# A change to a kernel

A Trainium2 kernel in Tile for eight cores. Each change is traced through the code before it is run; then its result is given, and at the end why.

## The inputs

From the reference program:

~~~python
kernel_name = 'mk_conv_preact_d1_conv_nhwc256_868303'
_drawn_inputs = setup_float32
def setup_float32(seed: int = 0):
    np.random.seed(seed)
    _w = jnp.asarray
    def _rec_inputs():
        import jax
        import jax.numpy as jnp
        _gk = jax.random.key(0)
        x = 7.22e-05 + 1 * jax.random.normal(jax.random.fold_in(_gk, 1), (32, 32, 32, 256), jnp.float32)
        return x
    x = _rec_inputs()
    def _L0_conv_setup():
        import jax, jax.numpy as jnp
        import numpy as np
        C = 256
        key = jax.random.key(0)
        ks = jax.random.split(key, 9)
        B, H, W = (32, 32, 32)
        s = C ** (-0.5)
        inputs = jax.random.normal(ks[0], (B, H, W, C), jnp.float32)
        Wq = jax.random.normal(ks[1], (C, C), jnp.float32) * s
        Wk = jax.random.normal(ks[2], (C, C), jnp.float32) * s
        Wv = jax.random.normal(ks[3], (C, C), jnp.float32) * s
        Wo = jax.random.normal(ks[4], (C, C), jnp.float32) * s
        bq = jnp.zeros((C,), jnp.float32)
        bk = jnp.zeros((C,), jnp.float32)
        bv = jnp.zeros((C,), jnp.float32)
        bo = jnp.zeros((C,), jnp.float32)
        return {'inputs': inputs, 'Wq': Wq, 'bq': bq, 'Wk': Wk, 'bk': bk, 'Wv': Wv, 'bv': bv, 'Wo': Wo, 'bo': bo}
    _L0_conv_all = _L0_conv_setup()
    _L0_conv_in = {k: v for k, v in _L0_conv_all.items() if k in ('Wq', 'bq', 'Wk', 'bk', 'Wv', 'bv', 'Wo', 'bo', )}
    del _L0_conv_all
    return {
        "x": x,
        "L0_conv_Wq": _L0_conv_in["Wq"],
        "L0_conv_bq": _L0_conv_in["bq"],
        "L0_conv_Wk": _L0_conv_in["Wk"],
        "L0_conv_bk": _L0_conv_in["bk"],
        "L0_conv_Wv": _L0_conv_in["Wv"],
        "L0_conv_bv": _L0_conv_in["bv"],
        "L0_conv_Wo": _L0_conv_in["Wo"],
        "L0_conv_bo": _L0_conv_in["bo"],
    }
def setup_float32(seed=0):
    import zlib
    import numpy as np
    out = dict(_drawn_inputs(seed))
    spreads = {'L0_conv_bq': (0.0, 0.8),
     'L0_conv_bk': (0.0, 0.8),
     'L0_conv_bv': (0.0, 0.1),
     'L0_conv_bo': (0.0, 0.1)}
    factors = {}
    for name, (base, spread) in spreads.items():
        noise = np.random.default_rng([zlib.crc32(name.encode()), seed]).standard_normal(out[name].shape)
        drawn = base * np.exp(spread * noise) if base else spread * noise
        out[name] = jnp.asarray(drawn.astype(out[name].dtype))
    for name, factor in factors.items():
        out[name] = (out[name] * factor).astype(out[name].dtype)
    return out
def setup_inputs():
    return {k: jnp.asarray(v).astype(jnp.bfloat16) for k, v in setup_float32(0).items()}
~~~

## The kernel

This version passes the check below.

~~~python
from contextlib import ExitStack
import concourse.bass as bass
import concourse.tile as tile
from concourse import mybir
from concourse.kernels.custom_comms import collective
from concourse.libnrt import (
    PhysicalAddress,
    get_dma_mask_from_physical,
    logical_to_physical_core_id,
)
F32 = mybir.dt.float32
BF16 = mybir.dt.bfloat16
ALU = mybir.AluOpType
ACT = mybir.ActivationFunctionType
ET = mybir.EngineType
N_CORES = 8
B = 4
C = 256
T = 1024
VW = 264
QT = 256
NU = B * T // QT
DEN_LO, DEN_HI = 1e-25, 1e25
PIECES = [(b, j, 4) for b in range(B - 1) for j in (0, 4)][:-1] + [
    (B - 2, 4, 2), (B - 2, 6, 2), (B - 1, 0, 2), (B - 1, 2, 2)] + [(B - 1, j, 1) for j in range(4, 8)]
SOLO = len(PIECES) - 7
def input_shard_spec():
    return {"x": (("core_a", "core_b", "hbm"), None, None, None)}
def _phys(arm, rank):
    base = arm.logical - arm.logical % 8
    return logical_to_physical_core_id(base + rank, arm.node_id_4 & 1, trn_type="TRN2")
def kernel(tc, ins, outs):
    nc = tc.nc
    x, out = ins["x"], outs[0]
    x_rows = x[:, :, :, :].rearrange("b h w c -> b (h w) c")
    x_d = x_rows.rearrange("b (j p) c -> b p j c", p=128)
    out_d = out[:, :, :, :].rearrange("b h w c -> b (h w) c").rearrange(
        "(r b) (j p) c -> b p r j c", b=B, p=128)
    with ExitStack() as es:
        const = es.enter_context(tc.sbuf_pool(name="const", bufs=1))
        big = es.enter_context(tc.sbuf_pool(name="big", bufs=1))
        work = es.enter_context(tc.sbuf_pool(name="work", bufs=2))
        ppool = es.enter_context(tc.sbuf_pool(name="ppool", bufs=3))
        small = es.enter_context(tc.sbuf_pool(name="small", bufs=4))
        ps_s = es.enter_context(tc.psum_pool(name="ps_s", bufs=2))
        ps_o = es.enter_context(tc.psum_pool(name="ps_o", bufs=2))
        ps_p = es.enter_context(tc.psum_pool(name="ps_p", bufs=2))
        xn = [big.tile([128, 8, C], BF16, name=f"xn{b}") for b in range(B)]
        xT = [big.tile([128, 2, T], BF16, name=f"xT{b}") for b in range(B)]
        wq = const.tile([128, 2, C], BF16, name="wq")
        wk = const.tile([128, 2, C], BF16, name="wk")
        wv = const.tile([128, 2, C], BF16, name="wv")
        wo = const.tile([128, 2, C], BF16, name="wo")
        bqc = const.tile([128, 2], BF16, name="bqc")
        bvc = const.tile([128, 2], BF16, name="bvc")
        bor = const.tile([1, C], BF16, name="bor")
        for i in range(4):
            nc.sync.dma_start(out=xn[0][:, 2 * i:2 * i + 2, :], in_=x_d[0][:, 2 * i:2 * i + 2, :])
        for t, nm in ((wq, "L0_conv_Wq"), (wk, "L0_conv_Wk"), (wv, "L0_conv_Wv"), (wo, "L0_conv_Wo")):
            nc.sync.dma_start(out=t[:], in_=ins[nm][:, :].rearrange("(k p) c -> p k c", p=128))
        with nc.allow_non_contiguous_dma(reason="256 bias values, one per partition"):
            nc.scalar.dma_start(out=bqc[:], in_=ins["L0_conv_bq"][:].rearrange("(e p) -> p e", p=128))
            nc.scalar.dma_start(out=bvc[:], in_=ins["L0_conv_bv"][:].rearrange("(e p) -> p e", p=128))
        nc.scalar.dma_start(out=bor[:], in_=ins["L0_conv_bo"][None, :])
        for b in range(1, B):
            nc.sync.dma_start_transpose(out=xT[b][:], in_=x_rows[b])
        for b in range(1, B):
            nc.sync.dma_start(out=xn[b][:], in_=x_d[b])
        es.enter_context(tc.manual_schedule(engines={ET.PE, ET.DVE, ET.Activation, ET.Pool}))
        warm = const.tile([128, 128], BF16, name="warm")
        nc.vector.memset(warm[:], 0.0)
        ident = const.tile([128, 128], BF16, name="ident")
        nc.gpsimd.memset(ident[:], 1.0)
        nc.gpsimd.affine_select(out=ident[:], in_=ident[:], pattern=[[-1, 128]], base=0,
                                channel_multiplier=1, compare_op=ALU.is_equal, fill=0.0)
        gmat = const.tile([128, 16, 8], F32, name="gmat")
        nc.gpsimd.memset(gmat[:], 1.0 / 8.0)
        nc.gpsimd.affine_select(out=gmat[:], in_=gmat[:], pattern=[[-8, 16], [0, 8]], base=0,
                                channel_multiplier=1, compare_op=ALU.is_ge, fill=0.0)
        nc.gpsimd.affine_select(out=gmat[:], in_=gmat[:], pattern=[[8, 16], [0, 8]], base=7,
                                channel_multiplier=-1, compare_op=ALU.is_ge, fill=0.0)
        gmat0 = const.tile([128, 16, 8], F32, name="gmat0")
        nc.gpsimd.tensor_scalar(gmat0[:], gmat[:], 1.0 / T, None, ALU.mult)
        ones = const.tile([128, 128], BF16, name="ones")
        nc.vector.memset(ones[:], 1.0)
        mhalf = const.tile([128, 2], F32, name="mhalf")
        nc.vector.memset(mhalf[:], -0.5)
        vt = [big.tile([128, 8, VW], BF16, name=f"vt{i}") for i in range(2)]
        for v in vt:
            nc.vector.memset(v[:, :, C:C + 1], 1.0)
        mm = const.tile([128, 2, C], BF16, name="mm")
        wp = const.tile([128, 2, C], BF16, name="wp")
        ucol = const.tile([128, 2], F32, name="ucol")
        bb = const.tile([128, C], F32, name="bb")
        bvs = const.tile([128, 2, 128], BF16, name="bvs")
        wT = {}
        def evac(eng, out, in_):
            (nc.scalar.copy if eng is nc.scalar else eng.tensor_copy)(out=out, in_=in_)
        def w_transpose(nm, w, eng):
            t = const.tile([128, 2, C], BF16, name=f"w{nm}T")
            pt = ps_o.tile([128, 2, C], BF16, name="pt", tag="o")
            for e in range(2):
                for k in range(2):
                    nc.tensor.transpose(pt[:, e, k * 128:(k + 1) * 128],
                                        w[:, k, e * 128:(e + 1) * 128], ident[:])
            evac(eng, t[:], pt[:])
            wT[nm] = t
        def w_product(dst, lt, rt, engs):
            for c in range(2):
                pm = ps_o.tile([128, C], F32, name="pm", tag="o")
                for e in range(2):
                    nc.tensor.matmul(pm[:], lhsT=lt[:, e, c * 128:(c + 1) * 128],
                                     rhs=rt[:, e, :], start=(e == 0), stop=(e == 1))
                evac(engs[c], dst[:, c, :], pm[:])
        def u_col():
            pu = ps_o.tile([128, 2], F32, name="pu", tag="o")
            for c in range(2):
                for e in range(2):
                    nc.tensor.matmul(pu[:, c:c + 1], lhsT=wT["k"][:, e, c * 128:(c + 1) * 128],
                                     rhs=bqc[:, e:e + 1], start=(e == 0), stop=(e == 1))
            nc.vector.tensor_copy(out=ucol[:], in_=pu[:])
        def b_row():
            pbb = ps_o.tile([128, C], F32, name="pbb", tag="o")
            for e in range(2):
                nc.tensor.matmul(pbb[:], lhsT=bvs[:, e, :], rhs=wo[:, e, :], start=(e == 0), stop=False)
            nc.tensor.matmul(pbb[:], lhsT=ones[0:1, :], rhs=bor[:], start=False, stop=True)
            nc.vector.tensor_copy(out=bb[:], in_=pbb[:])
        def group(pg, mv, mat):
            nc.tensor.matmul(pg.rearrange("p a b -> p (a b)"), lhsT=mat[:].rearrange("p a b -> p (a b)"),
                             rhs=mv[:].rearrange("p a b -> p (a b)"), start=True, stop=True)
            msq = small.tile([128, 2], F32, name="msq")
            g = small.tile([128, 2], F32, name="g")
            nc.vector.tensor_copy(out=g[:], in_=pg[:, :, 0])
            var = small.tile([128, 2], F32, name="var")
            nc.vector.tensor_scalar(var[:], pg[:, :, 1], 1e-5, None, ALU.add)
            nc.vector.tensor_tensor(msq[:], g[:], g[:], ALU.mult)
            for k in range(2):
                nc.vector.tensor_scalar(var[:, k:k + 1], var[:, k:k + 1], msq[:, k:k + 1], 1e-5,
                                        ALU.subtract, ALU.max)
            rstd = small.tile([128, 2], F32, name="rstd")
            nc.gpsimd.tensor_tensor(rstd[:], var[:], mhalf[:], ALU.pow)
            return g, rstd
        def normalise(b, g, rstd, cols, k, src=None):
            nc.vector.tensor_scalar(xT[b][:, k, cols], (src or xT[b][:, k, :])[:, cols], g[:, k:k + 1], rstd[:, k:k + 1],
                                    ALU.subtract, ALU.mult)
        halves = [slice(0, 512), slice(512, 1024)]
        stats = {}
        def norm_stats(b, k):
            if k == 0:
                stats[b] = small.tile([128, 2, 2, 6], F32, name="st"), small.tile([128, 2, 2], F32, name="mv")
            st, mv = stats[b]
            for h in range(2):
                nc.vector.bn_stats(out=st[:, k, h, :], in_=xT[b][:, k, halves[h]])
            nc.vector.bn_aggr(out=mv[:, k, :], in_=st[:, k, :, :].rearrange("p a b -> p (a b)"))
            if k:
                sq = small.tile([128, 2], F32, name="sq")
                nc.vector.tensor_tensor(sq[:], mv[:, :, 0], mv[:, :, 0], ALU.mult)
                nc.vector.tensor_tensor(mv[:, :, 1], mv[:, :, 1], sq[:], ALU.add)
        def norm_apply(b):
            pg = ps_p.tile([128, 2, 2], F32, name="pg", tag="p")
            g, rstd = group(pg[:], stats[b][1], gmat)
            for k in range(2):
                normalise(b, g, rstd, slice(0, T), k)
        tT = {}
        def proj_t(b, i, p=None):
            h, c = divmod(i, 2)
            if i == 0:
                tT[b] = work.tile([128, 2, T], BF16, name="tT")
            t = tT[b]
            cols = halves[h]
            if p is None:
                p = ps_p.tile([128, 512], F32, name="pt2", tag="p")[:]
            for k in range(2):
                nc.tensor.matmul(p, lhsT=mm[:, k, c * 128:(c + 1) * 128],
                                 rhs=xT[b][:, k, cols], start=(k == 0), stop=(k == 1))
            if c and b == 0:
                nc.vector.tensor_scalar(t[:, c, cols], p, ucol[:, c:c + 1], None, ALU.add)
            else:
                nc.scalar.activation(out=t[:, c, cols], in_=p, func=ACT.Identity, bias=ucol[:, c:c + 1])
        def proj_v(b, jj):
            v = vt[b % 2]
            p = ps_p.tile([128, 2, C], F32, name="pv", tag="p")
            for i in range(2):
                j = 2 * jj + i
                for k in range(2):
                    nc.tensor.matmul(p[:, i, :], lhsT=xT[b][:, k, j * 128:(j + 1) * 128],
                                     rhs=wp[:, k, :], start=(k == 0), stop=(k == 1))
            nc.vector.tensor_tensor(v[:, 2 * jj:2 * jj + 2, 0:C], p[:],
                                    bb[:].unsqueeze(1).broadcast_to([128, 2, C]), ALU.add)
        pT = {}
        def scores(u, mp):
            b, q = divmod(u, B)
            if mp == 0:
                pT[u] = ppool.tile([128, 8, QT], BF16, name="pT")
            p = ps_s.tile([128, 4, QT], F32, name="ps", tag="ps")
            for i in range(4):
                m = 4 * mp + i
                for k in range(2):
                    nc.tensor.matmul(p[:, i, :], lhsT=xT[b][:, k, m * 128:(m + 1) * 128],
                                     rhs=tT[b][:, k, q * QT:(q + 1) * QT],
                                     start=(k == 0), stop=(k == 1))
            nc.scalar.activation(out=pT[u][:, 4 * mp:4 * mp + 4, :], in_=p[:], func=ACT.Exp, scale=1.0 / 16.0)
        recv = [big.tile([128, 7, nj, C], BF16, name=f"recv{i}") for i, (_, _, nj) in enumerate(PIECES)]
        y = [big.tile([128, nj, C], BF16, name=f"y{i}") for i, (_, _, nj) in enumerate(PIECES)]
        y_at = {8 * b + j + d: (i, d) for i, (b, j, nj) in enumerate(PIECES) for d in range(nj)}
        rinv = const.tile([128, 2 * NU], F32, name="rinv")
        def attend(u, i):
            b, q = divmod(u, B)
            p = ps_o.tile([128, C + 1], F32, name="po", tag="o")
            for m in range(8):
                nc.tensor.matmul(p[:], lhsT=pT[u][:, m, i * 128:(i + 1) * 128],
                                 rhs=vt[b % 2][:, m, 0:C + 1], start=(m == 0), stop=(m == 7))
            n = 2 * u + i
            piece, d = y_at[n]
            r = rinv[:, n:n + 1]
            nc.vector.reciprocal(out=r, in_=p[:, C:C + 1])
            nc.vector.scalar_tensor_tensor(y[piece][:, d, :], p[:, 0:C], r, xn[b][:, 2 * q + i, :],
                                           ALU.mult, ALU.add)
            if d == PIECES[piece][2] - 1:
                ship(piece)
        flag = const.tile([128, 1], BF16, name="flag")
        flags = const.tile([128, N_CORES, 1], BF16, name="flags")
        unsafe = const.tile([1, 1], mybir.dt.int32, name="unsafe")
        def check_send():
            kept = const.tile([128, 2 * NU], F32, name="kept")
            same = const.tile([128, 2 * NU], F32, name="same")
            nc.vector.tensor_scalar(kept[:], rinv[:], 1.0 / DEN_HI, 1.0 / DEN_LO, ALU.max, ALU.min)
            with nc.allow_low_precision("counts up to 32"):
                nc.vector.scalar_tensor_tensor(same[:], kept[:], 1.0, rinv[:], ALU.mult, ALU.is_equal,
                                               accum_out=flag[:])
            cc = state["cc"]
            cc.remote_dma_broadcast_einops(flags[:], flag[:], remote_sem=cc.sems[-1], repeat="R p f -> S p R f")
        def check_recv():
            cc = state["cc"]
            cc.wait_inc(cc.sems[-1], 16, acquire=[flags[:]])
            pf = ps_o.tile([1, N_CORES], F32, name="pf", tag="o")
            nc.tensor.matmul(pf[:], lhsT=ones[:, 0:1], rhs=flags[:, :, 0], start=True, stop=True)
            count = small.tile([1, 1], F32, name="count")
            nc.vector.reduce_sum(out=count[:], in_=pf[:], axis=mybir.AxisListType.X)
            nc.vector.tensor_scalar(unsafe[:], count[:], float(N_CORES * 128 * 2 * NU), None, ALU.not_equal)
            return nc.values_load(unsafe[0:1, 0:1])
        y_all = nc.dram_tensor("y_all", [B * T, C], BF16)
        g_all = nc.dram_tensor("g_all", [N_CORES * B * T, C], BF16)
        def exact():
            for b in range(B):
                for i in range(4):
                    proj_t(b, i)
                for i in range(4):
                    proj_v(b, i)
                with tc.For_i(0, 8) as n:
                    p = ps_s.tile([128, 2, 512], F32, name="ps", tag="ps")
                    for h in range(2):
                        for k in range(2):
                            nc.tensor.matmul(p[:, h, :], lhsT=tT[b][:, k, bass.ds(n * 128, 128)],
                                             rhs=xT[b][:, k, h * 512:(h + 1) * 512],
                                             start=(k == 0), stop=(k == 1))
                    top = small.tile([128, 1], F32, name="top")
                    nc.vector.reduce_max(out=top[:], in_=p[:], axis=mybir.AxisListType.XY)
                    nc.vector.tensor_scalar(top[:], top[:], -1.0 / 16.0, None, ALU.mult)
                    pp = ppool.tile([128, 8, QT], BF16, name="pT")
                    nc.scalar.activation(out=pp[:, 0:4, :], in_=p[:].rearrange("p (a b) c -> p a (b c)", a=2)
                                         .rearrange("p a (b c) -> p (a b) c", c=QT),
                                         func=ACT.Exp, bias=top[:], scale=1.0 / 16.0)
                    row = pp[:].rearrange("p a b -> p (a b)")
                    pt = ps_p.tile([128, T], BF16, name="px", tag="p")
                    for m in range(8):
                        nc.tensor.transpose(pt[:, m * 128:(m + 1) * 128], row[:, m * 128:(m + 1) * 128], ident[:])
                    nc.vector.tensor_copy(out=row[:, T:2 * T], in_=pt[:])
                    po = ps_o.tile([128, C + 1], F32, name="po", tag="o")
                    for m in range(8):
                        nc.tensor.matmul(po[:], lhsT=row[:, T + m * 128:T + (m + 1) * 128],
                                         rhs=vt[b % 2][:, m, 0:C + 1], start=(m == 0), stop=(m == 7))
                    r = small.tile([128, 1], F32, name="r")
                    nc.vector.reciprocal(out=r[:], in_=po[:, C:C + 1])
                    yy = small.tile([128, C], BF16, name="yy")
                    nc.vector.scalar_tensor_tensor(yy[:], po[:, 0:C], r[:], xn[b][:, bass.ds(n, 1), :].rearrange("p a c -> p (a c)"), ALU.mult, ALU.add)
                    nc.gpsimd.dma_start(out=y_all[bass.ds(n * 128 + 8 * b * 128, 128), :], in_=yy[:])
            collective(tc, "AllGather", ALU.bypass, groups, [y_all[:, :]], [g_all[:, :]])
            nc.gpsimd.dma_start(out=out[:, :, :, :].rearrange("b h w c -> (b h w) c"), in_=g_all[:, :])
        groups = [list(range(N_CORES))]
        near, far = range(1, 4), range(4, 8)
        state = {"stack": ExitStack()}
        def ship(i):
            if i == 0:
                state["cc"] = state["stack"].enter_context(tc.collective(
                    replica_groups=groups, shared_outs=[r[:] for r in recv] + [flags[:]],
                    sems=2 * len(PIECES) - SOLO + 2))
            cc = state["cc"]
            b, j, nj = PIECES[i]
            sem = {r: cc.sems[i if i < SOLO else 2 * i - SOLO + (r in far)] for r in range(1, 8)}
            for arm in tc.SwitchCoreId([ET.Pool, ET.SP], n=256):
                rank = arm.logical % 8
                if rank:
                    dst = _phys(arm, 0)
                    pa = PhysicalAddress.from_phys(dst, node_id=arm.node_id_4)
                    cc.remote_dma(recv[i][:, rank - 1, :, :].rearrange("p a b -> p (a b)"),
                                  y[i][:].rearrange("p a b -> p (a b)"),
                                  remote_sem=sem[rank], local_sem=cc.sems[-2], pid=pa.pnc, routing_id=pa.rid,
                                  dma_engine_mask=get_dma_mask_from_physical(arm.pa.phys, dst))
                else:
                    if i == 0:
                        cc.wait_entry_barrier(synchronizes=[recv[i][:]])
                    nc.sync.dma_start(out=out_d[b][:, 0, j:j + nj, :], in_=y[i][:])
                    for ranks in (range(1, 8),) if i < SOLO else (near, far):
                        total = sum(bin(get_dma_mask_from_physical(_phys(arm, r), arm.pa.phys)).count("1")
                                    for r in ranks)
                        part = recv[i][:, ranks[0] - 1:ranks[-1], :, :]
                        cc.wait_inc(sem[ranks[0]], total, acquire=[part])
                        if nj > 2:
                            for r in ranks:
                                nc.sync.dma_start(out=out_d[b][:, r, j:j + nj, :], in_=recv[i][:, r - 1, :, :])
                        else:
                            for d in range(nj):
                                nc.sync.dma_start(out=out_d[b][:, ranks[0]:ranks[-1] + 1, j + d, :],
                                                  in_=part[:, :, d, :])
        def sent():
            cc = state["cc"]
            for arm in tc.SwitchCoreId([ET.Pool], n=256):
                if arm.logical % 8:
                    mask = get_dma_mask_from_physical(arm.pa.phys, _phys(arm, 0))
                    cc.wait_inc(cc.sems[-2], bin(mask).count("1") * len(PIECES),
                                acquire_for_writing=[t[:] for t in y], block_collective=True)
        pw = ps_o.tile([128, 128], F32, name="pw", tag="o")
        for i in range(20):
            nc.tensor.matmul(pw[:], lhsT=warm[:], rhs=warm[:], start=True, stop=True)
        px = [ps_p.tile([128, T], BF16, name="px", tag="p") for _ in range(2)]
        gram = ps_s.tile([128, 2, 512], F32, name="gram", tag="ps")
        sums = ps_s.tile([128, 2, 512], F32, name="sums", tag="ps")
        for j in range(8):
            for k in range(2):
                blk = xn[0][:, j, k * 128:(k + 1) * 128]
                nc.tensor.matmul(gram[:, k, 0:128], lhsT=blk, rhs=blk, start=(j == 0), stop=(j == 7))
                nc.tensor.matmul(sums[:, k, 0:1], lhsT=blk, rhs=ones[:, 0:1], start=(j == 0), stop=(j == 7))
                nc.tensor.transpose(px[k][:, j * 128:(j + 1) * 128], blk, ident[:])
        mv = small.tile([128, 2, 2], F32, name="mv0")
        for k in range(2):
            junk = small.tile([128, 128], F32, name="junk")
            nc.vector.scalar_tensor_tensor(junk[:], gram[:, k, 0:128], 1.0, ident[:], ALU.mult, ALU.mult,
                                           accum_out=mv[:, k, 1:2])
        nc.vector.tensor_copy(out=mv[:, :, 0], in_=sums[:, :, 0])
        w_transpose("q", wq, nc.scalar)
        w_transpose("k", wk, nc.scalar)
        g, rstd = group(sums[:, 0, 8:12].rearrange("p (a b) -> p a b", a=2), mv, gmat0)
        w_product(mm, wT["q"], wT["k"], (nc.scalar, nc.scalar))
        nc.gpsimd.tensor_copy(out=bvs[:], in_=bvc[:].unsqueeze(2).broadcast_to([128, 2, 128]))
        u_col()
        for h in range(2):
            for k in range(2):
                normalise(0, g, rstd, halves[h], k, px[k][:])
        w_transpose("v", wv, nc.scalar)
        first = ps_s.tile([128, 2, 512], F32, name="first", tag="ps")
        for i in range(2):
            proj_t(0, i, first[:, i, :])
        w_product(wp, wT["v"], wo, (nc.scalar, nc.scalar))
        proj_t(0, 2)
        proj_t(0, 3)
        b_row()
        for i in range(2):
            scores(0, i)
            proj_v(0, 2 * i)
            proj_v(0, 2 * i + 1)
        for u in range(NU):
            b, q = divmod(u, B)
            nxt = b + 1 < B
            for i in range(2):
                if u + 1 < NU:
                    scores(u + 1, i)
                if nxt and q == 1 and i == 1:
                    norm_apply(b + 1)
                if nxt and q >= 2:
                    for e in (2 * i, 2 * i + 1):
                        (proj_t if q == 2 else proj_v)(b + 1, e)
                attend(u, i)
                if nxt and q == 0:
                    norm_stats(b + 1, i)
        check_send()
        sent()
        bad = check_recv()
        state["stack"].close()
        with tc.If(bad != 0, preferred_fallthrough_block=False):
            exact()
~~~

## The check

Each version is built for the chip and then run in the instruction-level simulator with its race detector on. The run must end, and the outputs must be finite and agree with the reference within bounds. A version can fail by a data race, a semaphore race, a deadlock, NaN or inf, wrong values, a read of memory that it has not written, or a refusal by the build. The simulator fills memory that was never written with NaN and refuses most reads of bytes that still belong to an earlier tile. Tile gives a tile its slot at its first write; tiles of one tag take their slots in the order in which the code first writes them, while other ready work may be reordered; a deadlock over slots is found when the kernel is built. The race detector takes semaphore waits and drains, with what follows from them, as order. Queue order serves between TensorE's matmuls and transposes, except in the row-tile case below; on another engine it does not order a compute instruction's write after an earlier compute instruction's read, whatever the distance. It also counts as data races, when nothing orders them, two engines on one PSUM bank and 32-partition quadrant, reads included; two matmuls from different row tiles of one tiling mode into one bank and quadrant; and two Pool instructions in which different Q7 cores both read or both write the same 16 partitions, the cores being counted from each operand's start partition. A wait on an engine's compute instruction covers its earlier compute instructions. Most reads of SBUF or PSUM bytes last written under another tensor's name are refused, padding included.

## Change 1, to the kernel above

~~~diff
--- before.py
+++ after.py
@@ -59,9 +59,9 @@
         for t, nm in ((wq, "L0_conv_Wq"), (wk, "L0_conv_Wk"), (wv, "L0_conv_Wv"), (wo, "L0_conv_Wo")):
             nc.sync.dma_start(out=t[:], in_=ins[nm][:, :].rearrange("(k p) c -> p k c", p=128))
         with nc.allow_non_contiguous_dma(reason="256 bias values, one per partition"):
-            nc.scalar.dma_start(out=bqc[:], in_=ins["L0_conv_bq"][:].rearrange("(e p) -> p e", p=128))
-            nc.scalar.dma_start(out=bvc[:], in_=ins["L0_conv_bv"][:].rearrange("(e p) -> p e", p=128))
-        nc.scalar.dma_start(out=bor[:], in_=ins["L0_conv_bo"][None, :])
+            nc.sync.dma_start(out=bqc[:], in_=ins["L0_conv_bq"][:].rearrange("(e p) -> p e", p=128))
+            nc.sync.dma_start(out=bvc[:], in_=ins["L0_conv_bv"][:].rearrange("(e p) -> p e", p=128))
+        nc.sync.dma_start(out=bor[:], in_=ins["L0_conv_bo"][None, :])
         for b in range(1, B):
             nc.sync.dma_start_transpose(out=xT[b][:], in_=x_rows[b])
         for b in range(1, B):
@@ -118,7 +118,7 @@
                 for e in range(2):
                     nc.tensor.matmul(pu[:, c:c + 1], lhsT=wT["k"][:, e, c * 128:(c + 1) * 128],
                                      rhs=bqc[:, e:e + 1], start=(e == 0), stop=(e == 1))
-            nc.vector.tensor_copy(out=ucol[:], in_=pu[:])
+            evac(nc.scalar, ucol[:], pu[:])
         def b_row():
             pbb = ps_o.tile([128, C], F32, name="pbb", tag="o")
             for e in range(2):
@@ -126,8 +126,9 @@
             nc.tensor.matmul(pbb[:], lhsT=ones[0:1, :], rhs=bor[:], start=False, stop=True)
             nc.vector.tensor_copy(out=bb[:], in_=pbb[:])
         def group(pg, mv, mat):
-            nc.tensor.matmul(pg.rearrange("p a b -> p (a b)"), lhsT=mat[:].rearrange("p a b -> p (a b)"),
-                             rhs=mv[:].rearrange("p a b -> p (a b)"), start=True, stop=True)
+            for i, part in enumerate(mv):
+                nc.tensor.matmul(pg.rearrange("p a b -> p (a b)"), lhsT=mat[:].rearrange("p a b -> p (a b)"),
+                                 rhs=part[:].rearrange("p a b -> p (a b)"), start=(i == 0), stop=(i == len(mv) - 1))
             msq = small.tile([128, 2], F32, name="msq")
             g = small.tile([128, 2], F32, name="g")
             nc.vector.tensor_copy(out=g[:], in_=pg[:, :, 0])
@@ -141,7 +142,7 @@
             nc.gpsimd.tensor_tensor(rstd[:], var[:], mhalf[:], ALU.pow)
             return g, rstd
         def normalise(b, g, rstd, cols, k, src=None):
-            nc.vector.tensor_scalar(xT[b][:, k, cols], (src or xT[b][:, k, :])[:, cols], g[:, k:k + 1], rstd[:, k:k + 1],
+            nc.vector.tensor_scalar(xT[b][:, k, cols], src or xT[b][:, k, cols], g[:, k:k + 1], rstd[:, k:k + 1],
                                     ALU.subtract, ALU.mult)
         halves = [slice(0, 512), slice(512, 1024)]
         stats = {}
@@ -158,7 +159,7 @@
                 nc.vector.tensor_tensor(mv[:, :, 1], mv[:, :, 1], sq[:], ALU.add)
         def norm_apply(b):
             pg = ps_p.tile([128, 2, 2], F32, name="pg", tag="p")
-            g, rstd = group(pg[:], stats[b][1], gmat)
+            g, rstd = group(pg[:], stats[b][1:], gmat)
             for k in range(2):
                 normalise(b, g, rstd, slice(0, T), k)
         tT = {}
@@ -321,37 +322,43 @@
                     cc.wait_inc(cc.sems[-2], bin(mask).count("1") * len(PIECES),
                                 acquire_for_writing=[t[:] for t in y], block_collective=True)
         pw = ps_o.tile([128, 128], F32, name="pw", tag="o")
-        for i in range(20):
+        for i in range(18):
             nc.tensor.matmul(pw[:], lhsT=warm[:], rhs=warm[:], start=True, stop=True)
-        px = [ps_p.tile([128, T], BF16, name="px", tag="p") for _ in range(2)]
-        gram = ps_s.tile([128, 2, 512], F32, name="gram", tag="ps")
-        sums = ps_s.tile([128, 2, 512], F32, name="sums", tag="ps")
+        px = [ps_s.tile([128, 2, T], BF16, name="px", tag="ps") for _ in range(2)]
+        sums = [ps_p.tile([128, 8], F32, name="sums", tag="p") for _ in range(2)]
+        mv = [small.tile([128, 2, 2], F32, name="mv0") for _ in range(2)]
+        nc.vector.memset(mv[1][:], 0.0)
         for j in range(8):
+            h = j // 4
             for k in range(2):
                 blk = xn[0][:, j, k * 128:(k + 1) * 128]
-                nc.tensor.matmul(gram[:, k, 0:128], lhsT=blk, rhs=blk, start=(j == 0), stop=(j == 7))
-                nc.tensor.matmul(sums[:, k, 0:1], lhsT=blk, rhs=ones[:, 0:1], start=(j == 0), stop=(j == 7))
-                nc.tensor.transpose(px[k][:, j * 128:(j + 1) * 128], blk, ident[:])
-        mv = small.tile([128, 2, 2], F32, name="mv0")
+                nc.tensor.matmul(sums[k][:, 0:1], lhsT=blk, rhs=ones[:, 0:1], start=(j == 0), stop=(j == 7))
+                nc.tensor.transpose(px[h][:, k, (j % 4) * 128:(j % 4 + 1) * 128], blk, ident[:])
+            if j % 4 == 3:
+                junk = [small.tile([128, 512], BF16, name=f"junk{k}", bufs=2) for k in range(2)]
+                nc.scalar.activation(out=junk[0][:], in_=px[h][:, 0, 0:512], func=ACT.Square,
+                                     accum_out=mv[h][:, 0, 1:2])
+                nc.vector.scalar_tensor_tensor(junk[1][:], px[h][:, 1, 0:512], 1.0, px[h][:, 1, 0:512],
+                                               ALU.mult, ALU.mult, accum_out=mv[h][:, 1, 1:2])
         for k in range(2):
-            junk = small.tile([128, 128], F32, name="junk")
-            nc.vector.scalar_tensor_tensor(junk[:], gram[:, k, 0:128], 1.0, ident[:], ALU.mult, ALU.mult,
-                                           accum_out=mv[:, k, 1:2])
-        nc.vector.tensor_copy(out=mv[:, :, 0], in_=sums[:, :, 0])
+            nc.vector.tensor_copy(out=mv[0][:, k, 0:1], in_=sums[k][:, 0:1])
         w_transpose("q", wq, nc.scalar)
-        w_transpose("k", wk, nc.scalar)
-        g, rstd = group(sums[:, 0, 8:12].rearrange("p (a b) -> p a b", a=2), mv, gmat0)
+        w_transpose("k", wk, nc.vector)
+        g, rstd = group(sums[0][:, 4:8].rearrange("p (a b) -> p a b", a=2), mv, gmat0)
         w_product(mm, wT["q"], wT["k"], (nc.scalar, nc.scalar))
+        u_col()
+        nmr = small.tile([128, 1], F32, name="nmr")
+        nc.vector.scalar_tensor_tensor(nmr[:], g[:, 1:2], -1.0, rstd[:, 1:2], ALU.mult, ALU.mult)
+        for h in range(2):
+            normalise(0, g, rstd, halves[h], 0, px[h][:, 0, 0:512])
+            nc.scalar.activation(out=xT[0][:, 1, halves[h]], in_=px[h][:, 1, 0:512], func=ACT.Identity,
+                                 bias=nmr[:], scale=rstd[:, 1:2])
+        w_transpose("v", wv, nc.gpsimd)
         nc.gpsimd.tensor_copy(out=bvs[:], in_=bvc[:].unsqueeze(2).broadcast_to([128, 2, 128]))
-        u_col()
-        for h in range(2):
-            for k in range(2):
-                normalise(0, g, rstd, halves[h], k, px[k][:])
-        w_transpose("v", wv, nc.scalar)
         first = ps_s.tile([128, 2, 512], F32, name="first", tag="ps")
         for i in range(2):
             proj_t(0, i, first[:, i, :])
-        w_product(wp, wT["v"], wo, (nc.scalar, nc.scalar))
+        w_product(wp, wT["v"], wo, (nc.scalar, nc.vector))
         proj_t(0, 2)
         proj_t(0, 3)
         b_row()
~~~

### Trace

1. The diff, hunk by hunk.
 - Bias loads of `bqc`, `bvc`, `bor` move from the ACT queue to the SP queue.
 - `u_col` evacuates `pu` (tag "o") through `evac(nc.scalar, ...)`.
 - `group` takes a sequence of moment tiles and accumulates one matmul per entry.
 - `normalise` uses `src` as passed, without slicing it by `cols`; `norm_apply` passes `stats[b][1:]`.
 - The warm-up loop falls from 20 to 18. `px` moves to tag "ps" as `[128, 2, T]` BF16, and `sums` becomes two `[128, 8]` F32 tiles under tag "p". `gram` goes; `mv` becomes two tiles; squares are summed by ACT (k = 0) and DVE (k = 1) from `px`.
 - `w_transpose("k", ...)` evacuates on DVE, `w_transpose("v", ...)` on `nc.gpsimd`. `u_col` and the `bvs` copy move, and `nmr` is new.
 - Half of the normalise goes to ACT, and the second half of `wp` is evacuated on DVE.

2. Bias loads. The writers of `bqc`, `bvc` and `bor` are still DMAs into the same tiles, and the readers are the matmuls of `u_col` and `b_row` and the Pool copy into `bvs`. Tile generates the semaphore for each read after write, so the queue change alters only issue time. Closed.

3. PSUM space. `px` is 2 × 1024 × 2 = 4096 B, two banks, equal to `[128, 2, 512]` F32 of the other "ps" tiles; two slots give four banks. `sums` is 32 B padded to one bank under "p", whose largest tile is 2048 B; two slots give two banks. "o" gives two more. The total is eight, as before.

4. Transposes. For j = 0, h = 0: `px[0][:, k, 0:128]`. For j = 3: columns 384:512. For j = 4, h = 1: `px[1][:, k, 0:128]`. For j = 7: `px[1][:, k, 384:512]`. The plane step is T × 2 = 2048 B, so k = 0 and k = 1 are separate banks, and each transpose writes 128 contiguous 2-byte elements, an even run on an aligned word. The reads cover 0:512, exactly the written part. Each `sums[k]` has a bank to itself, so neither the start of the other k nor a transpose clears its bits between j = 0 and j = 7. Closed.

5. `group` with two parts. In the first use the parts are `mv[0]`, `mv[1]`. Who writes all four columns of each? `mv[0][:, k, 0:1]` comes from `sums[k]`, and `mv[0][:, k, 1:2]` from the two accumulator outputs at h = 0. `mv[1]` is memset to 0.0, then its `[:, k, 1:2]` is written at h = 1. The sum gives the whole sum in column 0 and both halves' squares in column 1, scaled by `gmat0`. The output `sums[0][:, 4:8]` starts a new group in a bank whose earlier group ended at j = 7; `first_mm` clears bits, not data, so column 0 stays readable. `stats[b][1:]` is a one-element tuple `(mv,)`, giving start and stop on the same matmul. Closed.

6. The DVE sum of squares: `nc.vector.scalar_tensor_tensor(junk[1][:], px[h][:, 1, 0:512], 1.0, px[h][:, 1, 0:512], ALU.mult, ALU.mult, accum_out=mv[h][:, 1, 1:2])`. Both tensor inputs lie in `px[h]`, which is PSUM. The Trainium skill, on PSUM, says that a VectorE instruction may take at most one tensor input from PSUM, and that with two the second is read as zeros with no error reported. The removed instruction had `gram` in PSUM and `ident` in SBUF, one each. On the chip the product would be zero, the second moment of channels 128..255 zero, and the variance clamped at 1e-5 after subtracting the squared mean. That is a fault: wrong values if the build lets it through, or a refusal if a builder check catches it. The code alone does not tell which.

7. The ACT sum of squares: `nc.scalar.activation(out=junk[0][:], in_=px[h][:, 0, 0:512], func=ACT.Square, accum_out=...)` has one bf16 PSUM read, allowed for ScalarE, and an SBUF output. It reads bank 0 of `px[h]` while DVE reads bank 1, so there is no shared bank. Closed.

8. `normalise` with `src`. `px[h][:, 0, 0:512]` has 512 columns and `xT[0][:, 0, halves[h]]` has 512; without `src`, `xT[b][:, k, cols]` matches `slice(0, T)`. The ACT half computes `rstd*x + (-g*rstd)`, with `nmr` made from `g[:, 1:2]` and `rstd[:, 1:2]`, the same formula for k = 1. Closed.

9. Slots. `first` needs a "ps" slot and takes `px[0]`'s after its normalise reads, all issued before `first`. `proj_t(0, 2)` and `proj_t(0, 3)` need "p" after `sums[0]` and `sums[1]`; the readers of both come earlier. No cycle shows. The moved `u_col` needs `wT["k"]` and `bqc`, both available, and `evac` to ACT is a PSUM read into SBUF. Closed.

10. `w_transpose("v", wv, nc.gpsimd)`. Inside, `pt = ps_o.tile([128, 2, C], BF16, name="pt", tag="o")` comes from `psum_pool`. Then `evac(eng, t[:], pt[:])` runs `(nc.scalar.copy if eng is nc.scalar else eng.tensor_copy)(out=out, in_=in_)`. With `eng = nc.gpsimd` this is `nc.gpsimd.tensor_copy(out=t[:], in_=pt[:])`. Does anything redirect it? The engine is named explicitly, not `nc.any`, and `evac` special-cases only ScalarE. The Trainium skill, on PSUM, says GpSimd has no PSUM read or write port and that any GpSimd op with a PSUM operand fails the back end's verifier. The call is unconditional and met once in every build. Two other Pool instructions, the `bvs` copy and the `rstd` power, have only SBUF operands.

11. The remaining places. `w_product(wp, ..., (nc.scalar, nc.vector))` copies `pm` by DVE, a legal PSUM read with an SBUF destination. `w_transpose("k", ..., nc.vector)` is likewise legal.

12. Ranking. The Pool copy out of PSUM in step 10 is certain and is met while the kernel is built, before any simulation. The two-PSUM-input DVE instruction of step 6 would either be refused too or give wrong values later. Both possibilities for step 6 come no earlier than a build refusal, so the forecast is that the build refuses the kernel over an operand the hardware does not allow.

Verdict before the run: the build refuses it (chance of passing: 2 in 100).

### Result

The version was refused by the build.

~~~text
AssertionError: scalar_tensor_tensor: in0 and in1 cannot both be in PSUM; an instruction reads at most one non-scalar input from PSUM (copy one to SBUF first)
~~~

## Trying a fix

Step 6 found it: `in0` and `in1` of `scalar_tensor_tensor` are both `px[h][:, 1, 0:512]`. A repair can supply an SBUF copy; `junk[1]` has the shape and dtype. Step 10's `w_transpose("v", wv, nc.gpsimd)` reads PSUM too, so its evacuation moves to VectorE.

~~~diff
--- before.py
+++ after.py
@@ -339,5 +339,6 @@
                 nc.scalar.activation(out=junk[0][:], in_=px[h][:, 0, 0:512], func=ACT.Square,
                                      accum_out=mv[h][:, 0, 1:2])
-                nc.vector.scalar_tensor_tensor(junk[1][:], px[h][:, 1, 0:512], 1.0, px[h][:, 1, 0:512],
+                nc.vector.tensor_copy(out=junk[1][:], in_=px[h][:, 1, 0:512])
+                nc.vector.scalar_tensor_tensor(junk[1][:], junk[1][:], 1.0, junk[1][:],
                                                ALU.mult, ALU.mult, accum_out=mv[h][:, 1, 1:2])
         for k in range(2):
@@ -354,5 +355,5 @@
             nc.scalar.activation(out=xT[0][:, 1, halves[h]], in_=px[h][:, 1, 0:512], func=ACT.Identity,
                                  bias=nmr[:], scale=rstd[:, 1:2])
-        w_transpose("v", wv, nc.gpsimd)
+        w_transpose("v", wv, nc.vector)
         nc.gpsimd.tensor_copy(out=bvs[:], in_=bvc[:].unsqueeze(2).broadcast_to([128, 2, 128]))
         first = ps_s.tile([128, 2, 512], F32, name="first", tag="ps")
~~~

The copy is exact, since `px` and `junk[1]` are both BF16, and the product then has only SBUF inputs. It writes in place over the same elements, and no tile or bank is added. VectorE may read `pt`, as it does for `"k"`. The open risks are faults hidden behind the refusal: the ScalarE accumulator into `mv[h]`, the two-part `group`, or the pointer `scale` of the ScalarE normalise. None shows in the code, so a pass is likely. Chance of passing: 83 in 100.

The patched version was refused by the build.

~~~text
ValueError: Not enough space for pool "small" with 7.75 kb per partition, max_allocated=0 in MemoryType.SB. There was 6.25 kb per partition left
Pool allocated at kernel.py:44
~~~

### A second try, on top of the first

The first patch removed the two-PSUM-input fault, and the build now shows a space fault it hid; that patch added no tile. Pool `small` asks 7.75 kb and 6.25 kb are left. Per partition, `junk0` and `junk1` are 512 BF16 values each, 1024 B, and `bufs=2` makes 4 kb. `yy` takes four slots of 512 B, 2 kb; `st` four of 96 B, 384 B; the eleven tags `msq`, `g`, `var`, `rstd`, `mv`, `sq`, `mv0`, `nmr`, `count`, `top` and `r` take 128 B each, 1408 B. The sum is 7.75 kb. Before change 1, `junk` held four slots of 512 B, 2 kb. A repair must free at least 1.5 kb. One buffer for each junk tag frees 2 kb and keeps the squares of both halves on their engines; nothing reads a junk tile after its half's sum.

~~~diff
--- before.py
+++ after.py
@@ -336,5 +336,5 @@
                 nc.tensor.transpose(px[h][:, k, (j % 4) * 128:(j % 4 + 1) * 128], blk, ident[:])
             if j % 4 == 3:
-                junk = [small.tile([128, 512], BF16, name=f"junk{k}", bufs=2) for k in range(2)]
+                junk = [small.tile([128, 512], BF16, name=f"junk{k}", bufs=1) for k in range(2)]
                 nc.scalar.activation(out=junk[0][:], in_=px[h][:, 0, 0:512], func=ACT.Square,
                                      accum_out=mv[h][:, 0, 1:2])
~~~

`small` falls to 5.75 kb against 6.25 kb left. The second half's junk tiles reuse the slots of the first half, each touched by one engine only, and the first users come earlier in that engine's order, so Tile's wait can be met without a cycle. The kernel before change 1 needed 5.625 kb here by the same count, and the other SBUF pools are unchanged. What remains is a fault that only the simulator would show, which the code does not suggest. Chance of passing: 86 in 100.

The patched version passed the check.

The run confirms that both operand faults and the space fault are gone from the build; the patched version was not run on a chip. The patch cures them. It gives up the Pool evacuation of `wT["v"]` and the second slot of each junk tag, and adds a VectorE copy per half. No run tested the `nc.gpsimd` line alone. The first forecast's "None shows in the code" is false: the junk sizes were printed.

## Why change 1 failed

The rule stands in the message and on the PSUM page of the Trainium skill: one VectorE instruction takes at most one tensor input from PSUM. The removed line kept it by pairing `gram` in PSUM with `ident` in SBUF.

The assertion fires while the kernel is traced, at `j == 3`, before `w_transpose("v", wv, nc.gpsimd)` is reached, so that line's Pool read of `pt` was never tested. By the same page GpSimd cannot access PSUM.

The second run showed a fault of space: a pool holds, for each tag, its `bufs` slots at the size of the largest tile, and all SBUF pools open together must fit a partition. The old `junk` was a quarter of the new pair's bytes per round, 512 B against 2048 B; the change cut the slots of each tag from four to two but, with two tags, doubled the total from 2 kb to 4 kb.

On a chip. The build refuses this version, so no program exists and nothing reaches a chip.

The trace in hindsight. The forecast was right that the build refuses the kernel over an operand. Step 6 found the cause, but step 12 gave first place to the Pool copy of step 10. The call of step 6 stands in the `j` loop, before `w_transpose("v", ...)`, and its assertion fired first. Step 6 left open whether a builder check exists ("wrong values if the build lets it through"); the result settles that it does. Step 10's fault stands by the skill page, but its call is not "met once in every build": this build stopped before it.

Step 3 counted PSUM, but no step counted SBUF. The larger junk tiles alone overfilled `small`, as the second run showed, so the change would have been refused even with legal operands.

To carry over. When a change moves a VectorE operand from SBUF to PSUM, or squares a PSUM tile with itself, count the PSUM tensor inputs of that one instruction; two are refused. Among several refusals raised while the kernel is traced, the first one traced is met. When a tile grows, multiply its new size by its slots and recount the SBUF pool, even for a scratch tile that nothing reads.
